# Vector-engine step ordering in the GAT kernel: a shared fence helper that carries the interleaved side work in decode, record making, the weighted sum and the wide-row passes

A Trainium2 kernel in raw Bass, reviewed for correctness before it was run.

## The reference

~~~python
import numpy as np
import jax
import jax.numpy as jnp
def _softmax(x, axis=-1):
    return jax.nn.softmax(x, axis=axis)
def _gelu(x):
    return jax.nn.gelu(x, approximate=True)
def _silu(x):
    return jax.nn.silu(x)
def _sigmoid(x):
    return jax.nn.sigmoid(x)
def _layernorm(x, axis=-1, eps=1e-5):
    m = jnp.mean(x, axis=axis, keepdims=True)
    v = jnp.var(x, axis=axis, keepdims=True)
    return (x - m) / jnp.sqrt(v + eps)
def _scatter_add(tgt, idx, src, axis=0):
    return tgt.at[idx].add(src)
def _segment_sum(src, seg, n):
    return jax.ops.segment_sum(src, seg, n)
kernel_name = 'mk_adj_preln_d1_adj_128_10e8f1'
def setup_inputs(seed: int = 0):
    np.random.seed(seed)
    _w = jnp.asarray
    def _rec_inputs():
        import jax
        import jax.numpy as jnp
        _gk = jax.random.key(seed)
        x = -0.000929 + 1 * jax.random.normal(jax.random.fold_in(_gk, 1), (8192, 128), jnp.float32)
        _a = jax.random.bernoulli(jax.random.fold_in(_gk, 2), 0.000488281, (8192, 8192))
        adj = _a.astype(jnp.int32)
        return x, adj
    x, adj = _rec_inputs()
    def _L0_gnn_setup():
        import jax, jax.numpy as jnp
        import numpy as np
        NEG_INF = -9000000000000000.0
        ALPHA = 0.2
        key = jax.random.key(seed)
        k1, k2, k3, k4 = jax.random.split(key, 4)
        N, F_in, F_out = (8192, 128, 128)
        x = jax.random.normal(k1, (N, F_in), dtype=jnp.float32)
        adj = jax.random.randint(k2, (N, N), 0, 2, dtype=jnp.int32)
        W = jax.random.normal(k3, (F_in, F_out), dtype=jnp.float32) * (1.0 / np.sqrt(F_in))
        a = jax.random.normal(k4, (2 * F_out, 1), dtype=jnp.float32) * (1.0 / np.sqrt(2 * F_out))
        return {'x': x, 'adj': adj, 'W': W, 'a': a}
    _L0_gnn_all = _L0_gnn_setup()
    _L0_gnn_in = {k: v for k, v in _L0_gnn_all.items() if k in ('W', 'a', )}
    del _L0_gnn_all
    return {
        "x": x,
        "adj": adj,
        "L0_gnn_W": _L0_gnn_in["W"],
        "L0_gnn_a": _L0_gnn_in["a"],
    }
def reference(x, adj, L0_gnn_W, L0_gnn_a):
    import jax
    import jax.numpy as jnp
    def _L0_gnn_ref(x, adj, W, a):
        import jax, jax.numpy as jnp
        import numpy as np
        NEG_INF = -9000000000000000.0
        ALPHA = 0.2
        h = x @ W
        F_out = h.shape[1]
        a_src = a[:F_out, 0]
        a_dst = a[F_out:, 0]
        s_src = h @ a_src
        s_dst = h @ a_dst
        e = jax.nn.leaky_relu(s_src[:, None] + s_dst[None, :], negative_slope=ALPHA)
        e = jnp.where(adj > 0, e, jnp.float32(NEG_INF))
        attention = jax.nn.softmax(e, axis=1)
        h_prime = attention @ h
        return h_prime
    h = jnp.maximum(_layernorm(x, axis=-1), 0.0)
    x = x + _L0_gnn_ref(h, adj, L0_gnn_W, L0_gnn_a)
    return x
_drawn_inputs = setup_inputs
def setup_inputs(seed=0):
    import zlib
    import numpy as np
    out = dict(_drawn_inputs(seed))
    spreads = {}
    factors = {}
    for name, (base, spread) in spreads.items():
        noise = np.random.default_rng([zlib.crc32(name.encode()), seed]).standard_normal(out[name].shape)
        drawn = base * np.exp(spread * noise) if base else spread * noise
        out[name] = jnp.asarray(drawn.astype(out[name].dtype))
    for name, factor in factors.items():
        out[name] = (out[name] * factor).astype(out[name].dtype)
    return out
~~~

## The kernel before

This version passed the check below.

Parts that the change does not touch are left out, as marked.

~~~python
import concourse.bass as bass
from concourse import mybir
from contextlib import ExitStack
P = 128
N = 8192
F = 128
TILES = N // P
QUARTER = TILES // 4
STAT_GROUPS = [(0, 8), (8, 16), (16, 32), (32, 48), (48, 64)]
FOUR = 4
FOURS = TILES // FOUR
BATCH = 2
BATCHES = TILES // BATCH
EARLY_MASKS = (2, 4, 7, 9, 11)
BUFS = 4
LOGITS_LAG = 2
SUM_LAG = 3
COUNT_LAG = 1
RECORD_LAG = 2
SUMS_LAG = 4
GROUP_ENDS = (9, 19, 31)
GROUPS = len(GROUP_ENDS)
GROUP_STARTS = (0, 10, 20)
LAST = BATCHES - 1
BY_TILE = (30, 31)
WORD_BANKS = ((6, 7), (0, 4))
BIT_COLS = 512
BITS = N // BIT_COLS
PARTS = 4
UNITS = BATCH * PARTS
PART = N // PARTS
PART_BITS = BITS // PARTS
STORE_RUNS = ((0, 5), (5, 10), (10, 14), (14, 15))
SLOTS = 8
OWN = 6
SHARED = SLOTS - OWN
COLUMNS = 2 * OWN + SHARED
WIDE = 16
ROW = F + 2
S_COL, D_COL = F, F + 1
MORE = WIDE - SLOTS
REC = MORE + 4
REC_S, REC_NODE, REC_ONE = MORE, MORE + 1, MORE + 2
SUMS = F + 2
EPS = 1e-5
ALPHA = 0.2
MASKED = 9e15
EXP_BIAS = 127 * BIT_COLS
MEAN_KEY = EXP_BIAS - 1
MAGIC = 0x5F3759DF
NEWTON_STEPS = 3
SKIP = 100000.0
# ... lines 53 to 68 left out
def gat_kernel(nc, x, adj, W, a, out):
    f32, bf16 = mybir.dt.float32, mybir.dt.bfloat16
    i32, u32 = mybir.dt.int32, mybir.dt.uint32
    ALU, ACT, AX = mybir.AluOpType, mybir.ActivationFunctionType, mybir.AxisListType
    table = nc.dram_tensor("table", (1 + N, ROW), f32).ap()
    mean_place, node_rows = table[0:1, :], table[1:1 + N, :]
    ctx = ExitStack()
    with ctx:
        def sb(name, shape, dt):
            return ctx.enter_context(nc.sbuf_tensor(name, shape, dt))
        def sem(name):
            return ctx.enter_context(nc.semaphore(name))
# ... lines 81 to 171 left out
        banks = ctx.enter_context(nc.psum_tensor("banks", [P, 8, 512], f32))
# ... lines 173 to 216 left out
        def _(sp):
            for k, (lo, hi) in enumerate(STAT_GROUPS):
                sp.dma_start(x_all[:, lo:hi, :].rearrange("p (q c) f -> p q (c f)", c=FOUR), x[lo * P:hi * P, :].rearrange("(q p c) f -> p q (c f)", p=P, c=FOUR)
                             ).then_inc(x_loaded[k], 16)
            def load_two(i, u):
# ... lines 222 to 227 left out
            def store_fours(lo, hi, group):
                sp.wait_ge(out_ready, hi * FOUR // BATCH)
                sp.dma_start(out[lo * FOUR * P:hi * FOUR * P, :].rearrange("(q p c) f -> p q (c f)", p=P, c=FOUR),
                             x_all[:, lo * FOUR:hi * FOUR, :].rearrange("p (q c) f -> p q (c f)", c=FOUR)
                             ).then_inc(out_stored[group], 16)
            def store_tiles(t, tiles, ready, group):
# ... lines 234 to 239 left out
            for lo, hi in STORE_RUNS:
                store_fours(lo, hi, group_of(lo * FOUR // BATCH))
            store_tiles((LAST - 1) * BATCH, BATCH, LAST, group_of(LAST))
            for b in range(BATCH):
# ... lines 244 to 263 left out
        def _(pool):
            nc.gpsimd.iota(diff, [[1, P]], base=0, channel_multiplier=-1).then_inc(iotas, 1)
            nc.gpsimd.iota(column, [[1, P]], base=1, channel_multiplier=0).then_inc(iotas, 1)
            nc.gpsimd.iota(node0[:], [[1, BATCH]], base=0, channel_multiplier=FOUR).then_inc(iotas, 1)
            nc.gpsimd.iota(key_parts[:, 0, :], [[0, 2], [1, 256]], base=0, channel_multiplier=0).then_inc(iotas, 1)
            nc.gpsimd.iota(key_parts[:, 1, :], [[1, 2], [0, 256]], base=0, channel_multiplier=0).then_inc(iotas, 1)
            nc.gpsimd.memset(w_x[:], 0.0).then_inc(iotas, 1)
            def normalize(g, par):
# ... lines 272 to 274 left out
                for b in (2, 3):
                    t = g * FOUR + b
                    ins = nc.gpsimd.tensor_scalar(normed[par][:, b], x_all[:, t, :], mv_all[:, t, 0:1], rstd[:, t:t + 1],
                                                  ALU.subtract, ALU.mult)
                ins.then_inc(normed_pool, 1)
            for g in range(FOURS):
# ... lines 281 to 294 left out
            def gather_batch(i):
# ... lines 296 to 298 left out
                if i == LAST:
                    pool.wait_ge(index_ready, indexed(i, 1))
                    gather(buf, 0, OWN, end_gathers_done[0])
                    pool.wait_ge(index_ready, indexed(i))
                    gather(buf, OWN, SLOTS, end_gathers_done[0])
                    gather(buf, SLOTS, COLUMNS, end_gathers_done[1])
                elif i in BY_TILE:
                    pool.wait_ge(index_ready, indexed(i, 1))
                    gather(buf, 0, OWN, gathers_done[buf])
                    pool.wait_ge(index_ready, indexed(i))
                    gather(buf, OWN, COLUMNS, gathers_done[buf])
                else:
                    pool.wait_ge(index_ready, indexed(i))
                    gather(buf, 0, COLUMNS, gathers_done[buf])
            def wide_gather(g):
                pool.wait_ge(w_index_ready, g + 1)
                for k in range(MORE):
                    nc.gpsimd.indirect_dma_start(
                        w_gathered[:, k, :], None, table, bass.IndirectOffsetOnAxis(w_index[:, g, k:k + 1], 0),
                        bounds_check=N, oob_is_err=False).then_inc(w_gathers, 16)
                nc.gpsimd.indirect_dma_start(
                    w_x[:, g, :], None, x, bass.IndirectOffsetOnAxis(w_index[:, g, MORE:MORE + 1], 0),
                    bounds_check=N - 1, oob_is_err=False).then_inc(w_gathers, 16)
            def wide_store(g):
                pool.wait_ge(out_stored[g], stores_in[g])
                pool.wait_ge(w_out_ready, g + 1)
                nc.gpsimd.indirect_dma_start(
                    out, bass.IndirectOffsetOnAxis(w_index[:, g, MORE:MORE + 1], 0), w_x[:, g, :], None,
                    bounds_check=N - 1, oob_is_err=False).then_inc(w_stored, 16)
            for i in range(BATCHES):
# ... lines 329 to 336 left out
        def _(act):
# ... lines 338 to 344 left out
            def normalize(g, par):
# ... lines 346 to 348 left out
                for b in (0, 1):
                    t = g * FOUR + b
                    ins = nc.scalar.activation(normed[par][:, b], tile_of(x_all, t), ACT.Identity,
                                               bias=nbias[:, bass.ds(t, 1)], scale=rstd[:, bass.ds(t, 1)])
# ... lines 353 to 359 left out
            def take_rows(g, par):
                act.wait_ge(projected, g + 1)
                nc.scalar.copy(rows_all[:, bass.ds(g * FOUR, FOUR), :].rearrange("p (u w) n -> p u (w n)", u=2),
                               banks[:, 2 + 2 * par:4 + 2 * par, 0:2 * ROW]).then_inc(rows_ready, 1)
            def project(g, par, first=False, last=False):
# ... lines 365 to 369 left out
            def store_rows(k):
                act.wait_ge(rows_ready, (k + 1) * (FOURS // 4))
                act.dma_start(node_rows[k * QUARTER * P:(k + 1) * QUARTER * P, :].rearrange("(q p c) n -> p q (c n)", p=P, c=FOUR),
                              rows_all[:, k * QUARTER:(k + 1) * QUARTER, :].rearrange("p (q c) n -> p q (c n)", c=FOUR)
                              ).then_inc(rows_stored[k], 16)
            def mask(i, u):
# ... lines 376 to 388 left out
            def softmax(i):
                act.wait_ge(logits_ready, i + 1)
                nc.scalar.activation(prob[:, i % 2], e2[:, i % 2], ACT.Exp).then_inc(exp_ready, 1)
            def softmax_tile(i, b):
                act.wait_ge(logits_ready, i + 1 + b)
                nc.scalar.activation(prob[:, i % 2, b], e2[:, i % 2, b], ACT.Exp).then_inc(exp_ready, 1)
            def wide_softmax(g):
                act.wait_ge(w_logits, g + 1)
                nc.scalar.activation(w_prob[:], w_score[:], ACT.Exp, bias=w_m[:, 0:1]).then_inc(w_exp, 1)
            for i in range(BATCHES):
                for u in range(len(EARLY_MASKS) if i == 0 else 0, UNITS):
# ... lines 400 to 421 left out
                        act.wait_ge(dn_tr, t * (TILES // 4) + j + 1)
                        nc.scalar.copy(e_blk, dense_e[:, bass.ds(j * (4 * P), 4 * P)].rearrange("p (b f) -> p b f", b=4)
                                       ).then_inc(dn_blk, 1)
                        act.wait_ge(dn_tr, t * (TILES // 4) + j + 2)
                        act.wait_ge(dn_mm, t * (TILES // 4) + j + 1)
                        nc.scalar.copy(p_t, banks[:, 4, :].rearrange("p (b f) -> p b f", b=4)).then_inc(dn_pt, 1)
        @block.vector
        def _(dve):
            done = Count(dve_step)
            def settled():
                dve.wait_ge(dve_step, done.value())
            v = nc.vector
            v.memset(ones[:], 1.0)
            v.memset(ones_b[:], 1.0)
            v.memset(zeros[:], 0.0)
            v.memset(wide_base[:], 1.0)
            v.memset(node_base[:], 0.0)
            v.memset(unfit_all[:], 0.0)
            v.memset(mean_row[:], 0.0)
            v.memset(unfit[:], 0.0)
            done.add(v.memset(minus_half[:], -0.5))
            dve.wait_ge(iotas, 6)
            v.tensor_scalar(ident[:], diff, 0.0, None, ALU.is_equal)
            v.tensor_scalar(before[:], diff, 0.0, None, ALU.is_gt)
            done.add(v.tensor_copy(column_1[:], column))
            settled()
            v.memset(rec[:], 1.0).then_inc(const_made, 1)
            def statistics(k):
                lo, hi = STAT_GROUPS[k]
# ... lines 451 to 462 left out
                square, factor = newton[:, 0, 0:hi - lo], newton[:, 1, 0:hi - lo]
                done.add(v.tensor_scalar(square.bitcast(i32), var_e[:, lo:hi].bitcast(i32), 1, None, ALU.arith_shift_right))
                settled()
                done.add(v.tensor_scalar(rstd[:, lo:hi].bitcast(i32), square.bitcast(i32), -1.0, float(MAGIC),
                                         ALU.mult, ALU.add))
                for _ in range(NEWTON_STEPS):
# ... lines 469 to 475 left out
                v.scalar_tensor_tensor(nbias[:, lo:hi], mv_all[:, lo:hi, 0], -1.0, rstd[:, lo:hi], ALU.mult, ALU.mult
                                       ).then_inc(rstd_ready, (hi - lo) // FOUR)
            for k in range(len(STAT_GROUPS)):
                statistics(k)
            for c in range(BITS):
                v.tensor_scalar(bit_ident[:, c], ident[:], float(1 << c) / 2, None, ALU.mult)
            done.add(v.tensor_scalar(key_tmp, key_parts[:, 0], ident[:, 0:1], 1.0 / BIT_COLS, ALU.mult, ALU.mult))
            settled()
            done.add(v.tensor_scalar(rest[:, 0], key_parts[:, 1], ident[:, 1:2], 256.0 / BIT_COLS, ALU.mult, ALU.mult))
            settled()
            done.add(v.tensor_tensor(key_tmp, key_tmp, rest[:, 0], ALU.add))
            settled()
            done.add(v.tensor_scalar(fence[:], ident[:, 2:3], -0.5, None, ALU.mult))
            settled()
            v.tensor_scalar(key_rows[:], key_tmp, fence[:, 0:1], None, ALU.add).then_inc(keys_made, 1)
            dve.wait_ge(relu_ready, FOURS)
            done.add(v.tensor_reduce(r_sum[:], r_sums[:], AX.X, ALU.add))
            settled()
            v.tensor_scalar(r_sum_cols[:], ones[:], r_sum[:, 0:1], None, ALU.mult).then_inc(r_summed, 1)
# ... lines 495 to 498 left out
            dve.wait_ge(w_ready, 1)
            done.add(v.memset(w_gathered[:], 0.0))
            dve.wait_ge(sd_ready, 1)
            def find_words(i, b):
                bank = banks[:, WORD_BANKS[i % 2][b]]
                dve.wait_ge(part_packed, i * UNITS + PARTS * (b + 1))
                done.add(v.max(words[:, b, 0:8], bank))
                settled()
                v.match_replace(rest[:, b], words[:, b, 0:8], bank, -float(1 << BITS)).then_inc(words_read, 1)
                dve.wait_ge(words_read, i * BATCH + b + 1)
                done.add(v.max(words[:, b, 8:16], rest[:, b]))
                settled()
            def decode(i, lo=0, hi=BATCH, beside=()):
                B, par = slice(lo, hi), i % BUFS
                beside = iter(beside)
                v.tensor_scalar(unfit[:, 0, B], words[:, B, WIDE - 1], float(1 << (BITS - 1)) - 1 + 1 / BIT_COLS, None, ALU.add)
                done.add(v.tensor_scalar(wi[0][:, B], words[:, B], float(BIT_COLS), None, ALU.mult))
                settled()
                next(beside, None)
                v.tensor_scalar(wi[1][:, B], wi[0][:, B], BIT_COLS - 1, None, ALU.bitwise_and)
                done.add(v.tensor_scalar(wi[2][:, B], wi[0][:, B], 9, None, ALU.arith_shift_right))
                settled()
                next(beside, None)
                done.add(v.tensor_scalar(wf[0][:, B], wi[2][:, B], float(1 << (BITS - 1)), None, ALU.add))
                settled()
                next(beside, None)
                v.tensor_scalar(wi[0][:, B], wf[0][:, B].bitcast(i32), 23, None, ALU.logical_shift_right)
                done.add(v.tensor_scalar(top_bit[:, B], wf[0][:, B].bitcast(i32), 0x7F800000, None, ALU.bitwise_and))
                settled()
                next(beside, None)
                v.scalar_tensor_tensor(cand[:, B, 0:WIDE], wi[0][:, B], float(BIT_COLS), wi[1][:, B], ALU.mult, ALU.add)
                done.add(v.tensor_tensor(wf[1][:, B], wf[0][:, B], top_bit[:, B].bitcast(f32), ALU.subtract))
                settled()
                next(beside, None)
                v.tensor_scalar(cand[:, B, 0:1], cand[:, B, 0:1], float(MEAN_KEY), None, ALU.max)
                v.tensor_scalar(wi[2][:, B], wf[1][:, B].bitcast(i32), 23, None, ALU.logical_shift_right)
                done.add(v.tensor_scalar(top_bit[:, B], wf[1][:, B].bitcast(i32), 0x7F800000, None, ALU.bitwise_and))
                settled()
                next(beside, None)
                v.tensor_tensor(wf[2][:, B], wf[1][:, B], top_bit[:, B].bitcast(f32), ALU.subtract)
                done.add(v.scalar_tensor_tensor(cand[:, B, WIDE:], wi[2][:, B], float(BIT_COLS), wi[1][:, B], ALU.mult, ALU.add))
                settled()
                next(beside, None)
                for b in range(lo, hi):
                    ins = v.max(top[:, b, 0:8], cand[:, b])
                done.add(ins)
                settled()
                next(beside, None)
                own = index[:, par, :].rearrange("p (b k) -> p b k", b=BATCH)[:, B, 0:OWN]
                v.tensor_scalar(skip[:, B], top[:, B, 0:SLOTS], float(MEAN_KEY), SKIP, ALU.is_lt, ALU.mult)
                if hi < BATCH:
                    done.add(v.tensor_scalar(valid[:, par, 0], top[:, 0, 0:SLOTS], float(MEAN_KEY), None, ALU.is_ge))
                    settled()
                    next(beside, None)
                    v.scalar_tensor_tensor(own, top[:, B, 0:OWN], -float(MEAN_KEY), skip[:, B, 0:OWN],
                                           ALU.add, ALU.add).then_inc(index_ready, 1)
                    v.scalar_tensor_tensor(mine[:, B], top[:, B, OWN:SLOTS], -float(MEAN_KEY), skip[:, B, OWN:SLOTS],
                                           ALU.add, ALU.add)
                else:
                    if lo == 0:
                        v.tensor_scalar(valid[:, par, 0], top[:, 0, 0:SLOTS], float(MEAN_KEY), None, ALU.is_ge)
                    v.tensor_scalar(valid[:, par, 1, SHARED:], top[:, 1, 0:OWN], float(MEAN_KEY), None, ALU.is_ge)
                    done.add(v.tensor_scalar(valid_b[:], top[:, 1, OWN:SLOTS], float(MEAN_KEY), None, ALU.is_ge))
                    settled()
                    next(beside, None)
                    v.scalar_tensor_tensor(own, top[:, B, 0:OWN], -float(MEAN_KEY), skip[:, B, 0:OWN],
                                           ALU.add, ALU.add)
                    v.scalar_tensor_tensor(mine[:, B], top[:, B, OWN:SLOTS], -float(MEAN_KEY), skip[:, B, OWN:SLOTS],
                                           ALU.add, ALU.add)
                    done.add(v.tensor_tensor(both[:], valid[:, par, 0, OWN:], valid_b[:], ALU.mult))
                    settled()
                    next(beside, None)
                    v.tensor_tensor(valid[:, par, 1, 0:SHARED], valid_b[:], both[:], ALU.subtract)
                    v.tensor_tensor(moved[:], both[:], top[:, 1, OWN:SLOTS], ALU.mult)
                    done.add(v.scalar_tensor_tensor(mine[:, 1], both[:], SKIP, mine[:, 1], ALU.mult, ALU.add))
                    settled()
                    next(beside, None)
                    v.tensor_tensor(index[:, par, OWN:SLOTS], mine[:, 0], mine[:, 1], ALU.min).then_inc(index_ready, 1)
                v.tensor_scalar(cand_half[:, B], cand[:, B], float(EXP_BIAS), 0.5, ALU.is_ge, ALU.subtract)
                v.tensor_reduce(unfit[:, 1, B], wf[2][:, B], AX.X, ALU.max)
                done.add(v.tensor_scalar(masked[:, par, B], valid[:, par, B], 1.0, MASKED, ALU.subtract, ALU.mult))
                settled()
                next(beside, None)
                v.tensor_reduce(unfit[:, 2, B], cand_half[:, B], AX.X, ALU.add)
                for b in range(lo, hi):
                    ins = v.match_replace(cand[:, b], top[:, b, 0:8], cand[:, b], 0.0)
                done.add(ins)
                settled()
                for b in range(lo, hi):
                    ins = v.max(top[:, b, 8:16], cand[:, b])
                done.add(ins)
                settled()
                for _ in beside:
                    done.add(v.memset(fence[:], 0.0))
                    settled()
            def make_records(i):
                ring = i % BUFS
                if i >= BUFS:
                    dve.wait_ge(records_added, i - BUFS + 1)
                last_two = slice(WIDE - SHARED, WIDE)
                v.tensor_tensor(ninth[:, 1:2], top[:, 1, SLOTS:SLOTS + 1], moved[:, 0:1], ALU.max)
                v.tensor_copy(ninth[:, 0:1], top[:, 0, SLOTS:SLOTS + 1])
                v.tensor_copy(rec[:, ring, 0, 0:MORE], top[:, 0, SLOTS:])
                v.tensor_copy(rec[:, ring, 1, 0:MORE - SHARED], top[:, 1, SLOTS:WIDE - SHARED])
                v.tensor_tensor(rec[:, ring, 1, MORE - SHARED:MORE], top[:, 1, last_two], moved[:], ALU.max)
                v.scalar_tensor_tensor(unfit[:, 4], top[:, 1, last_two], float(EXP_BIAS), both[:], ALU.is_ge, ALU.mult)
                v.tensor_copy(rec[:, ring, :, REC_S], sd_all[:, i * BATCH:(i + 1) * BATCH, 0])
                done.add(v.tensor_scalar(rec[:, ring, :, REC_NODE], node0[:], float(i // 2 * FOUR * P + i % 2 * BATCH), None, ALU.add))
                settled()
                v.tensor_scalar(is_wide[:, ring], ninth[:], float(EXP_BIAS), None, ALU.is_ge).then_inc(wide_flagged, 1)
                done.add(v.tensor_tensor(unfit_all[:], unfit_all[:], unfit[:], ALU.max))
            def place_wide(i):
                par = i % BUFS
                dve.wait_ge(wide_flagged, i + 1)
                dve.wait_ge(prefix_ready, i + 1)
                v.scalar_tensor_tensor(pos[:], banks[:, 2, 0:BATCH], wide_base[:, 0:1], is_wide[:, par], ALU.add, ALU.mult)
                yield
                v.tensor_tensor(wide_base[:], wide_base[:], banks[:, 2, BATCH:BATCH + 1], ALU.add)
                v.tensor_scalar(unfit[:, 3], pos[:], float(P), None, ALU.subtract)
                if i >= BUFS:
                    dve.wait_ge(sums_added, i - BUFS + 1)
# ... lines 620 to 626 left out
            def logits(i, lo=0, hi=BATCH):
                par, B, two = i % BUFS, slice(lo, hi), i % 2
                if i == LAST:
                    dve.wait_ge(end_gathers_done[0], 16 * SLOTS)
                    if hi == BATCH:
                        dve.wait_ge(end_gathers_done[1], 16 * OWN)
                else:
                    dve.wait_ge(gathers_done[par], 16 * COLUMNS * (i // BUFS + 1))
                for b in range(lo, hi):
                    v.tensor_scalar(e[:, b], g_view[par][b][:, :, D_COL], sd_all[:, i * BATCH + b, 0:1], None, ALU.add)
                yield
                v.scalar_tensor_tensor(e2[:, two, B], e[:, B], ALPHA, e[:, B], ALU.mult, ALU.max)
                yield
                v.tensor_tensor(e[:, B], e2[:, two, B], masked[:, par, B], ALU.add)
                yield
                v.tensor_reduce(max_sum[:, par, B, 0], e[:, B], AX.X, ALU.max)
                yield
                v.tensor_tensor(e2[:, two, B], e[:, B], max_sum[:, par, B, 0:1].to_broadcast([P, hi - lo, SLOTS]), ALU.subtract
                                ).then_inc(logits_ready, 1)
                yield
            def alone(steps):
                for _ in steps:
                    done.add(v.memset(fence[:], 0.0))
                    settled()
            def weighted_sum(i, lo=0, hi=BATCH, beside=()):
                par, B, two = i % BUFS, slice(lo, hi), i % 2
                beside = iter(beside)
                dve.wait_ge(exp_ready, i + 1 + (lo if i == LAST else 0))
                l4 = max_sum[:, par, B, 1]
                next(beside, None)
                done.add(v.tensor_reduce(l4, prob[:, two, B], AX.X, ALU.add))
                settled()
                next(beside, None)
                done.add(v.reciprocal(r4[:, B], l4))
                settled()
                next(beside, None)
                done.add(v.tensor_tensor(weight[:, B], prob[:, two, B], r4[:, B].unsqueeze(2).to_broadcast([P, hi - lo, SLOTS]), ALU.mult))
                at = [x_all[:, i * BATCH + b, :] for b in range(BATCH)]
                for k in range(SLOTS):
                    settled()
                    next(beside, None)
                    for b in range(lo, hi):
                        ins = v.scalar_tensor_tensor(at[b], g_view[par][b][:, k, 0:F], weight[:, b, k:k + 1], at[b],
                                                     ALU.mult, ALU.add)
                    if k < SLOTS - 1:
                        done.add(ins)
                ins.then_inc(out_ready, 1)
            def wide_index(g):
                dve.wait_ge(records_closed, g + 1)
                if g:
                    dve.wait_ge(w_out_ready, g)
                settled()
                v.tensor_copy(w_rec[:], banks[:, 3, 0:REC]).then_inc(records_read, 1)
                dve.wait_ge(records_read, g + 1)
                v.tensor_scalar(w_tmp[:, 0], w_rec[:, 0:MORE], float(EXP_BIAS), SKIP, ALU.is_lt, ALU.mult)
                v.tensor_scalar(w_valid[:], w_rec[:, 0:MORE], float(EXP_BIAS), None, ALU.is_ge)
                done.add(v.tensor_scalar(w_m[:, 0:1], w_rec[:, REC_ONE:REC_ONE + 1], -SKIP, SKIP, ALU.mult, ALU.add))
                settled()
                done.add(v.scalar_tensor_tensor(w_index[:, g, 0:MORE], w_rec[:, 0:MORE], -float(MEAN_KEY), w_tmp[:, 0],
                                                ALU.add, ALU.add))
                settled()
                v.tensor_tensor(w_index[:, g, MORE:MORE + 1], w_rec[:, REC_NODE:REC_NODE + 1], w_m[:, 0:1], ALU.add
                                ).then_inc(w_index_ready, 1)
            def wide_logits(g):
                dve.wait_ge(w_gathers, 16 * (MORE + 1) * (g + 1))
                settled()
                done.add(v.tensor_scalar(w_tmp[:, 0], w_gathered[:, :, D_COL], w_rec[:, REC_S:REC_S + 1], None, ALU.add))
                settled()
                done.add(v.scalar_tensor_tensor(w_tmp[:, 1], w_tmp[:, 0], ALPHA, w_tmp[:, 0], ALU.mult, ALU.max))
                settled()
                done.add(v.tensor_tensor(w_tmp[:, 0], w_tmp[:, 1], w_valid[:], ALU.mult))
                settled()
                done.add(v.tensor_scalar(w_tmp[:, 1], w_valid[:], 1.0, MASKED, ALU.subtract, ALU.mult))
                settled()
                done.add(v.tensor_tensor(w_score[:, 0:MORE], w_tmp[:, 0], w_tmp[:, 1], ALU.add))
                settled()
                dve.wait_ge(sums_closed, g + 1)
                sums = banks[:, sums_banks[g], 0:SUMS]
                done.add(v.tensor_copy(w_score[:, MORE:MORE + 1], sums[:, F:F + 1]))
                settled()
                v.tensor_reduce(w_m[:, 0:1], w_score[:], AX.X, ALU.max, negate=True).then_inc(w_logits, 1)
                done.add(v.scalar_tensor_tensor(w_first[:], w_x[:, g, :], -1.0, sums[:, 0:F], ALU.mult, ALU.add))
            def wide_sum(g):
                sums = banks[:, sums_banks[g], 0:SUMS]
                dve.wait_ge(w_exp, g + 1)
                settled()
                done.add(v.tensor_tensor(w_prob[:, MORE:MORE + 1], w_prob[:, MORE:MORE + 1], sums[:, F + 1:F + 2], ALU.mult))
                settled()
                done.add(v.tensor_reduce(w_m[:, 1:2], w_prob[:], AX.X, ALU.add))
                settled()
                done.add(v.tensor_scalar(w_m[:, 0:1], w_m[:, 1:2], 0.5, None, ALU.max))
                settled()
                done.add(v.reciprocal(w_m[:, 1:2], w_m[:, 0:1]))
                settled()
                done.add(v.tensor_scalar(w_prob[:], w_prob[:], w_m[:, 1:2], None, ALU.mult))
                settled()
                done.add(v.tensor_scalar(w_first[:], w_first[:], w_prob[:, MORE:MORE + 1], None, ALU.mult))
                for k in range(0, MORE, 2):
                    settled()
                    for j, part in ((k, w_x[:, g, :]), (k + 1, w_first[:])):
                        ins = v.scalar_tensor_tensor(part, w_gathered[:, j, 0:F], w_prob[:, j:j + 1], part,
                                                     ALU.mult, ALU.add)
                    done.add(ins)
                settled()
                v.tensor_tensor(w_x[:, g, :], w_x[:, g, :], w_first[:], ALU.add).then_inc(w_out_ready, 1)
            def wide_steps(i):
                for g in range(GROUPS - 1):
                    if i == GROUP_ENDS[g] + 2:
# ... lines 735 to 739 left out
            for i in range(LAST):
# ... lines 741 to 743 left out
                if i >= SUM_LAG:
                    weighted_sum(i - SUM_LAG, beside=logits(i - LOGITS_LAG))
                elif i >= LOGITS_LAG:
                    alone(logits(i - LOGITS_LAG))
                find_words(i, 1)
                decode(i, 1 if i in BY_TILE else 0, BATCH, beside=place_wide(i - COUNT_LAG) if i >= COUNT_LAG else ())
                make_records(i)
                wide_steps(i)
            find_words(LAST, 0)
            decode(LAST, 0, 1)
            weighted_sum(LAST - 3, beside=logits(LAST - 2))
            find_words(LAST, 1)
            decode(LAST, 1, BATCH, beside=place_wide(LAST - 1))
            make_records(LAST)
            alone(logits(LAST - 1))
            alone(place_wide(LAST))
            done.add(v.tensor_tensor(unfit_all[:], unfit_all[:], unfit[:], ALU.max))
            settled()
            done.add(v.tensor_reduce(unfit_top[:], unfit_all[:], AX.XY, ALU.max))
            settled()
            v.tensor_scalar(unfit_top[:], unfit_top[:], 0.0, None, ALU.is_gt).then_inc(unfit_ready, 1)
# ... lines 765 to 777 left out
            with dve.If(unfit_nodes > 0):
# ... lines 779 to 781 left out
                with dve.Fori(0, FOURS) as q:
                    for c in range(FOUR):
                        dve.wait_ge(dn_bcast, q * FOUR + (c + 1))
                        v.tensor_scalar(d_diag, ident[:], sd_all[:, q * FOUR + c, 1:2], None, ALU.mult).then_inc(dn_diag, 1)
                        dve.wait_ge(dn_bcast, q * FOUR + (c + 2))
                        v.tensor_copy(dense_d[:, bass.ds(q * (FOUR * P), FOUR * P)].rearrange("p (n c) -> p n c", c=FOUR)[:, :, c],
                                      banks[:, 4, 0:P]).then_inc(dn_row, 1)
                dve.wait_ge(dn_row, TILES + 1)
                v.memset(d_diag, 0.0).then_inc(dn_row, 1)
                with dve.Fori(0, TILES) as t:
# ... lines 792 to 800 left out
                    dense_settled()
                    dense.add(v.scalar_tensor_tensor(dense_e, dense_e, ALPHA, dense_e, ALU.mult, ALU.max))
                    dense_settled()
                    dense.add(v.tensor_tensor(dense_e, dense_e, dense_m, ALU.mult))
                    dense_settled()
                    dense.add(v.tensor_scalar(dense_m, dense_m, 1.0, MASKED, ALU.subtract, ALU.mult))
                    dense_settled()
                    dense.add(v.tensor_tensor(dense_e, dense_e, dense_m, ALU.add))
                    dense_settled()
                    v.tensor_reduce(cols[:, 0:1], dense_e, AX.X, ALU.max, negate=True).then_inc(dn_max, 1)
                    dve.wait_ge(dn_exp, t + 1)
                    dense.add(v.reciprocal(cols[:, 2:3], cols[:, 1:2]))
                    dense_settled()
                    dve.wait_ge(dn_sum, t + 1)
                    dve.wait_ge(dn_out, 16 * t + 16)
                    v.scalar_tensor_tensor(o_row, banks[:, 5, 0:F], cols[:, 2:3], x_row, ALU.mult, ALU.add).then_inc(dn_o, 1)
                    dense.add(v.memset(fence[:], 0.0))
        @block.tensor
        def _(pe):
# ... lines 820 to 827 left out
            def transpose_rows(g, par):
                pe.wait_ge(normed_act, g + 1)
                pe.wait_ge(normed_pool, g + 1)
                if not among_first_two(g):
                    pe.wait_ge(relu_ready, g - 1)
                for b in range(FOUR):
                    ins = nc.tensor.transpose(banks[:, par, b * P:(b + 1) * P], normed[par][:, b], ident[:])
                ins.then_inc(transposed, 1)
            def project(g, par):
                pe.wait_ge(relu_ready, g + 1)
                if not among_first_two(g):
                    pe.wait_ge(rows_ready, g - 1)
                for b in range(FOUR):
                    at = b % 2 * ROW
                    ins = mm(banks[:, 2 + 2 * par + b // 2, at:at + ROW], relu_t[par][:, b], w_ext[:], start=True, stop=True)
# ... lines 843 to 856 left out
            def pack(i, u):
# ... lines 858 to 866 left out
                for c in range(PART_BITS):
                    ins = mm(bank, bit_ident[:, h * PART_BITS + c], mask_buf[:, u, c * BIT_COLS:(c + 1) * BIT_COLS],
                             start=False, stop=(h == PARTS - 1 and c == PART_BITS - 1))
                ins.then_inc(part_packed, 1)
# ... lines 871 to 882 left out
            def add_records(i):
# ... lines 884 to 888 left out
                for b in range(BATCH):
                    ins = mm(banks[:, 3, 0:REC], one_hot[:, i % BUFS, b], rec[:, i % BUFS, b], start=False, stop=False)
                ins.then_inc(records_added, 1)
                if i in GROUP_ENDS:
                    add_zeros(records, start=False, stop=True).then_inc(records_closed, 1)
            def add_sums(i):
                group = group_of(i)
                if i in GROUP_STARTS:
                    if sums_banks[group] in sums_banks[:group]:
                        pe.wait_ge(w_out_ready, sums_banks.index(sums_banks[group]) + 1)
                    add_zeros(sums[group], start=True, stop=False)
                pe.wait_ge(out_ready, i + 1 + (BATCH - 1 if i == LAST else 0))
                bank = sums_banks[group]
# ... lines 902 to 905 left out
                if i in GROUP_ENDS:
                    add_zeros(sums[group], start=False, stop=True).then_inc(sums_closed, 1)
            def add_zeros(region, start, stop):
                return mm(region, ones[:], zeros[:, 0:region.shape[1]], start=start, stop=stop)
            records = banks[:, 3, 0:REC]
            sums = [banks[:, bank, 0:SUMS] for bank in sums_banks]
            for i in range(BATCHES):
                pack(i, 0)
# ... lines 914 to 961 left out
def kernel(**inputs):
# ... lines 963 to 967 left out
    for name in ("x", "adj", "L0_gnn_W", "L0_gnn_a"):
        arrays[f"in_{name}"] = np.ascontiguousarray(inputs[name])
        args.append(nc.dram_tensor(f"in_{name}", arrays[f"in_{name}"].shape,
                                   mybir.dt.from_np(arrays[f"in_{name}"].dtype), kind="ExternalInput").ap())
    args.append(nc.dram_tensor("out", (N, F), mybir.dt.float32, kind="ExternalOutput").ap())
# ... lines 973 to 975 left out
~~~

## The change

The change replaces the repeated "increment on the last operation, wait, advance the side generator" sequence with one helper, `fenced(beside)`. The helper issues the next step of the interleaved work, then a tiny memset of `fence` that increments `dve_step`, and waits for that memset. One short instruction thus closes both the main operation and the side step before dependent work starts. The arithmetic and the cross-engine signals stay as they were.

~~~diff
--- before.py
+++ after.py
@@ -430,8 +430,12 @@
             done = Count(dve_step)
             def settled():
                 dve.wait_ge(dve_step, done.value())
             v = nc.vector
+            def fenced(beside=iter(())):
+                next(beside, None)
+                done.add(v.memset(fence[:], 0.0))
+                settled()
             v.memset(ones[:], 1.0)
             v.memset(ones_b[:], 1.0)
             v.memset(zeros[:], 0.0)
             v.memset(wide_base[:], 1.0)
@@ -511,87 +515,70 @@
             def decode(i, lo=0, hi=BATCH, beside=()):
                 B, par = slice(lo, hi), i % BUFS
                 beside = iter(beside)
                 v.tensor_scalar(unfit[:, 0, B], words[:, B, WIDE - 1], float(1 << (BITS - 1)) - 1 + 1 / BIT_COLS, None, ALU.add)
-                done.add(v.tensor_scalar(wi[0][:, B], words[:, B], float(BIT_COLS), None, ALU.mult))
-                settled()
-                next(beside, None)
+                v.tensor_scalar(wi[0][:, B], words[:, B], float(BIT_COLS), None, ALU.mult)
+                fenced(beside)
                 v.tensor_scalar(wi[1][:, B], wi[0][:, B], BIT_COLS - 1, None, ALU.bitwise_and)
-                done.add(v.tensor_scalar(wi[2][:, B], wi[0][:, B], 9, None, ALU.arith_shift_right))
-                settled()
-                next(beside, None)
-                done.add(v.tensor_scalar(wf[0][:, B], wi[2][:, B], float(1 << (BITS - 1)), None, ALU.add))
-                settled()
-                next(beside, None)
+                v.tensor_scalar(wi[2][:, B], wi[0][:, B], 9, None, ALU.arith_shift_right)
+                fenced(beside)
+                v.tensor_scalar(wf[0][:, B], wi[2][:, B], float(1 << (BITS - 1)), None, ALU.add)
+                fenced(beside)
                 v.tensor_scalar(wi[0][:, B], wf[0][:, B].bitcast(i32), 23, None, ALU.logical_shift_right)
-                done.add(v.tensor_scalar(top_bit[:, B], wf[0][:, B].bitcast(i32), 0x7F800000, None, ALU.bitwise_and))
-                settled()
-                next(beside, None)
+                v.tensor_scalar(top_bit[:, B], wf[0][:, B].bitcast(i32), 0x7F800000, None, ALU.bitwise_and)
+                fenced(beside)
                 v.scalar_tensor_tensor(cand[:, B, 0:WIDE], wi[0][:, B], float(BIT_COLS), wi[1][:, B], ALU.mult, ALU.add)
-                done.add(v.tensor_tensor(wf[1][:, B], wf[0][:, B], top_bit[:, B].bitcast(f32), ALU.subtract))
-                settled()
-                next(beside, None)
+                v.tensor_tensor(wf[1][:, B], wf[0][:, B], top_bit[:, B].bitcast(f32), ALU.subtract)
+                fenced(beside)
                 v.tensor_scalar(cand[:, B, 0:1], cand[:, B, 0:1], float(MEAN_KEY), None, ALU.max)
                 v.tensor_scalar(wi[2][:, B], wf[1][:, B].bitcast(i32), 23, None, ALU.logical_shift_right)
-                done.add(v.tensor_scalar(top_bit[:, B], wf[1][:, B].bitcast(i32), 0x7F800000, None, ALU.bitwise_and))
-                settled()
-                next(beside, None)
+                v.tensor_scalar(top_bit[:, B], wf[1][:, B].bitcast(i32), 0x7F800000, None, ALU.bitwise_and)
+                fenced(beside)
                 v.tensor_tensor(wf[2][:, B], wf[1][:, B], top_bit[:, B].bitcast(f32), ALU.subtract)
-                done.add(v.scalar_tensor_tensor(cand[:, B, WIDE:], wi[2][:, B], float(BIT_COLS), wi[1][:, B], ALU.mult, ALU.add))
-                settled()
-                next(beside, None)
+                v.scalar_tensor_tensor(cand[:, B, WIDE:], wi[2][:, B], float(BIT_COLS), wi[1][:, B], ALU.mult, ALU.add)
+                fenced(beside)
                 for b in range(lo, hi):
-                    ins = v.max(top[:, b, 0:8], cand[:, b])
-                done.add(ins)
-                settled()
-                next(beside, None)
+                    v.max(top[:, b, 0:8], cand[:, b])
+                fenced(beside)
                 own = index[:, par, :].rearrange("p (b k) -> p b k", b=BATCH)[:, B, 0:OWN]
                 v.tensor_scalar(skip[:, B], top[:, B, 0:SLOTS], float(MEAN_KEY), SKIP, ALU.is_lt, ALU.mult)
                 if hi < BATCH:
-                    done.add(v.tensor_scalar(valid[:, par, 0], top[:, 0, 0:SLOTS], float(MEAN_KEY), None, ALU.is_ge))
-                    settled()
-                    next(beside, None)
+                    v.tensor_scalar(valid[:, par, 0], top[:, 0, 0:SLOTS], float(MEAN_KEY), None, ALU.is_ge)
+                    fenced(beside)
                     v.scalar_tensor_tensor(own, top[:, B, 0:OWN], -float(MEAN_KEY), skip[:, B, 0:OWN],
                                            ALU.add, ALU.add).then_inc(index_ready, 1)
                     v.scalar_tensor_tensor(mine[:, B], top[:, B, OWN:SLOTS], -float(MEAN_KEY), skip[:, B, OWN:SLOTS],
                                            ALU.add, ALU.add)
                 else:
                     if lo == 0:
                         v.tensor_scalar(valid[:, par, 0], top[:, 0, 0:SLOTS], float(MEAN_KEY), None, ALU.is_ge)
                     v.tensor_scalar(valid[:, par, 1, SHARED:], top[:, 1, 0:OWN], float(MEAN_KEY), None, ALU.is_ge)
-                    done.add(v.tensor_scalar(valid_b[:], top[:, 1, OWN:SLOTS], float(MEAN_KEY), None, ALU.is_ge))
-                    settled()
-                    next(beside, None)
+                    v.tensor_scalar(valid_b[:], top[:, 1, OWN:SLOTS], float(MEAN_KEY), None, ALU.is_ge)
+                    fenced(beside)
                     v.scalar_tensor_tensor(own, top[:, B, 0:OWN], -float(MEAN_KEY), skip[:, B, 0:OWN],
                                            ALU.add, ALU.add)
                     v.scalar_tensor_tensor(mine[:, B], top[:, B, OWN:SLOTS], -float(MEAN_KEY), skip[:, B, OWN:SLOTS],
                                            ALU.add, ALU.add)
-                    done.add(v.tensor_tensor(both[:], valid[:, par, 0, OWN:], valid_b[:], ALU.mult))
-                    settled()
-                    next(beside, None)
+                    v.tensor_tensor(both[:], valid[:, par, 0, OWN:], valid_b[:], ALU.mult)
+                    fenced(beside)
                     v.tensor_tensor(valid[:, par, 1, 0:SHARED], valid_b[:], both[:], ALU.subtract)
                     v.tensor_tensor(moved[:], both[:], top[:, 1, OWN:SLOTS], ALU.mult)
-                    done.add(v.scalar_tensor_tensor(mine[:, 1], both[:], SKIP, mine[:, 1], ALU.mult, ALU.add))
-                    settled()
-                    next(beside, None)
+                    v.scalar_tensor_tensor(mine[:, 1], both[:], SKIP, mine[:, 1], ALU.mult, ALU.add)
+                    fenced(beside)
                     v.tensor_tensor(index[:, par, OWN:SLOTS], mine[:, 0], mine[:, 1], ALU.min).then_inc(index_ready, 1)
                 v.tensor_scalar(cand_half[:, B], cand[:, B], float(EXP_BIAS), 0.5, ALU.is_ge, ALU.subtract)
                 v.tensor_reduce(unfit[:, 1, B], wf[2][:, B], AX.X, ALU.max)
-                done.add(v.tensor_scalar(masked[:, par, B], valid[:, par, B], 1.0, MASKED, ALU.subtract, ALU.mult))
-                settled()
-                next(beside, None)
+                v.tensor_scalar(masked[:, par, B], valid[:, par, B], 1.0, MASKED, ALU.subtract, ALU.mult)
+                fenced(beside)
                 v.tensor_reduce(unfit[:, 2, B], cand_half[:, B], AX.X, ALU.add)
                 for b in range(lo, hi):
-                    ins = v.match_replace(cand[:, b], top[:, b, 0:8], cand[:, b], 0.0)
-                done.add(ins)
-                settled()
+                    v.match_replace(cand[:, b], top[:, b, 0:8], cand[:, b], 0.0)
+                fenced()
                 for b in range(lo, hi):
-                    ins = v.max(top[:, b, 8:16], cand[:, b])
-                done.add(ins)
-                settled()
+                    v.max(top[:, b, 8:16], cand[:, b])
+                fenced()
                 for _ in beside:
-                    done.add(v.memset(fence[:], 0.0))
-                    settled()
+                    fenced()
             def make_records(i):
                 ring = i % BUFS
                 if i >= BUFS:
                     dve.wait_ge(records_added, i - BUFS + 1)
@@ -602,10 +589,10 @@
                 v.tensor_copy(rec[:, ring, 1, 0:MORE - SHARED], top[:, 1, SLOTS:WIDE - SHARED])
                 v.tensor_tensor(rec[:, ring, 1, MORE - SHARED:MORE], top[:, 1, last_two], moved[:], ALU.max)
                 v.scalar_tensor_tensor(unfit[:, 4], top[:, 1, last_two], float(EXP_BIAS), both[:], ALU.is_ge, ALU.mult)
                 v.tensor_copy(rec[:, ring, :, REC_S], sd_all[:, i * BATCH:(i + 1) * BATCH, 0])
-                done.add(v.tensor_scalar(rec[:, ring, :, REC_NODE], node0[:], float(i // 2 * FOUR * P + i % 2 * BATCH), None, ALU.add))
-                settled()
+                v.tensor_scalar(rec[:, ring, :, REC_NODE], node0[:], float(i // 2 * FOUR * P + i % 2 * BATCH), None, ALU.add)
+                fenced()
                 v.tensor_scalar(is_wide[:, ring], ninth[:], float(EXP_BIAS), None, ALU.is_ge).then_inc(wide_flagged, 1)
                 done.add(v.tensor_tensor(unfit_all[:], unfit_all[:], unfit[:], ALU.max))
             def place_wide(i):
                 par = i % BUFS
@@ -645,22 +632,19 @@
                                 ).then_inc(logits_ready, 1)
                 yield
             def alone(steps):
                 for _ in steps:
-                    done.add(v.memset(fence[:], 0.0))
-                    settled()
+                    fenced()
             def weighted_sum(i, lo=0, hi=BATCH, beside=()):
                 par, B, two = i % BUFS, slice(lo, hi), i % 2
                 beside = iter(beside)
                 dve.wait_ge(exp_ready, i + 1 + (lo if i == LAST else 0))
                 l4 = max_sum[:, par, B, 1]
                 next(beside, None)
-                done.add(v.tensor_reduce(l4, prob[:, two, B], AX.X, ALU.add))
-                settled()
-                next(beside, None)
-                done.add(v.reciprocal(r4[:, B], l4))
-                settled()
-                next(beside, None)
+                v.tensor_reduce(l4, prob[:, two, B], AX.X, ALU.add)
+                fenced(beside)
+                v.reciprocal(r4[:, B], l4)
+                fenced(beside)
                 done.add(v.tensor_tensor(weight[:, B], prob[:, two, B], r4[:, B].unsqueeze(2).to_broadcast([P, hi - lo, SLOTS]), ALU.mult))
                 at = [x_all[:, i * BATCH + b, :] for b in range(BATCH)]
                 for k in range(SLOTS):
                     settled()
@@ -679,48 +663,48 @@
                 v.tensor_copy(w_rec[:], banks[:, 3, 0:REC]).then_inc(records_read, 1)
                 dve.wait_ge(records_read, g + 1)
                 v.tensor_scalar(w_tmp[:, 0], w_rec[:, 0:MORE], float(EXP_BIAS), SKIP, ALU.is_lt, ALU.mult)
                 v.tensor_scalar(w_valid[:], w_rec[:, 0:MORE], float(EXP_BIAS), None, ALU.is_ge)
-                done.add(v.tensor_scalar(w_m[:, 0:1], w_rec[:, REC_ONE:REC_ONE + 1], -SKIP, SKIP, ALU.mult, ALU.add))
-                settled()
-                done.add(v.scalar_tensor_tensor(w_index[:, g, 0:MORE], w_rec[:, 0:MORE], -float(MEAN_KEY), w_tmp[:, 0],
-                                                ALU.add, ALU.add))
-                settled()
+                v.tensor_scalar(w_m[:, 0:1], w_rec[:, REC_ONE:REC_ONE + 1], -SKIP, SKIP, ALU.mult, ALU.add)
+                fenced()
+                v.scalar_tensor_tensor(w_index[:, g, 0:MORE], w_rec[:, 0:MORE], -float(MEAN_KEY), w_tmp[:, 0],
+                                                ALU.add, ALU.add)
+                fenced()
                 v.tensor_tensor(w_index[:, g, MORE:MORE + 1], w_rec[:, REC_NODE:REC_NODE + 1], w_m[:, 0:1], ALU.add
                                 ).then_inc(w_index_ready, 1)
             def wide_logits(g):
                 dve.wait_ge(w_gathers, 16 * (MORE + 1) * (g + 1))
                 settled()
-                done.add(v.tensor_scalar(w_tmp[:, 0], w_gathered[:, :, D_COL], w_rec[:, REC_S:REC_S + 1], None, ALU.add))
-                settled()
-                done.add(v.scalar_tensor_tensor(w_tmp[:, 1], w_tmp[:, 0], ALPHA, w_tmp[:, 0], ALU.mult, ALU.max))
-                settled()
-                done.add(v.tensor_tensor(w_tmp[:, 0], w_tmp[:, 1], w_valid[:], ALU.mult))
-                settled()
-                done.add(v.tensor_scalar(w_tmp[:, 1], w_valid[:], 1.0, MASKED, ALU.subtract, ALU.mult))
-                settled()
-                done.add(v.tensor_tensor(w_score[:, 0:MORE], w_tmp[:, 0], w_tmp[:, 1], ALU.add))
-                settled()
+                v.tensor_scalar(w_tmp[:, 0], w_gathered[:, :, D_COL], w_rec[:, REC_S:REC_S + 1], None, ALU.add)
+                fenced()
+                v.scalar_tensor_tensor(w_tmp[:, 1], w_tmp[:, 0], ALPHA, w_tmp[:, 0], ALU.mult, ALU.max)
+                fenced()
+                v.tensor_tensor(w_tmp[:, 0], w_tmp[:, 1], w_valid[:], ALU.mult)
+                fenced()
+                v.tensor_scalar(w_tmp[:, 1], w_valid[:], 1.0, MASKED, ALU.subtract, ALU.mult)
+                fenced()
+                v.tensor_tensor(w_score[:, 0:MORE], w_tmp[:, 0], w_tmp[:, 1], ALU.add)
+                fenced()
                 dve.wait_ge(sums_closed, g + 1)
                 sums = banks[:, sums_banks[g], 0:SUMS]
-                done.add(v.tensor_copy(w_score[:, MORE:MORE + 1], sums[:, F:F + 1]))
-                settled()
+                v.tensor_copy(w_score[:, MORE:MORE + 1], sums[:, F:F + 1])
+                fenced()
                 v.tensor_reduce(w_m[:, 0:1], w_score[:], AX.X, ALU.max, negate=True).then_inc(w_logits, 1)
                 done.add(v.scalar_tensor_tensor(w_first[:], w_x[:, g, :], -1.0, sums[:, 0:F], ALU.mult, ALU.add))
             def wide_sum(g):
                 sums = banks[:, sums_banks[g], 0:SUMS]
                 dve.wait_ge(w_exp, g + 1)
                 settled()
-                done.add(v.tensor_tensor(w_prob[:, MORE:MORE + 1], w_prob[:, MORE:MORE + 1], sums[:, F + 1:F + 2], ALU.mult))
-                settled()
-                done.add(v.tensor_reduce(w_m[:, 1:2], w_prob[:], AX.X, ALU.add))
-                settled()
-                done.add(v.tensor_scalar(w_m[:, 0:1], w_m[:, 1:2], 0.5, None, ALU.max))
-                settled()
-                done.add(v.reciprocal(w_m[:, 1:2], w_m[:, 0:1]))
-                settled()
-                done.add(v.tensor_scalar(w_prob[:], w_prob[:], w_m[:, 1:2], None, ALU.mult))
-                settled()
+                v.tensor_tensor(w_prob[:, MORE:MORE + 1], w_prob[:, MORE:MORE + 1], sums[:, F + 1:F + 2], ALU.mult)
+                fenced()
+                v.tensor_reduce(w_m[:, 1:2], w_prob[:], AX.X, ALU.add)
+                fenced()
+                v.tensor_scalar(w_m[:, 0:1], w_m[:, 1:2], 0.5, None, ALU.max)
+                fenced()
+                v.reciprocal(w_m[:, 1:2], w_m[:, 0:1])
+                fenced()
+                v.tensor_scalar(w_prob[:], w_prob[:], w_m[:, 1:2], None, ALU.mult)
+                fenced()
                 done.add(v.tensor_scalar(w_first[:], w_first[:], w_prob[:, MORE:MORE + 1], None, ALU.mult))
                 for k in range(0, MORE, 2):
                     settled()
                     for j, part in ((k, w_x[:, g, :]), (k + 1, w_first[:])):
~~~

## The check

The check is the build for the chip, then a run in the instruction-level simulator with its race detector on. The run must end, and the outputs must be finite and agree with the reference within bounds. The ways it can end:

A. it passes
B. a data race: two accesses to the same memory (SBUF, PSUM or DRAM) that nothing orders, a PSUM bank conflict among them
C. a semaphore race: a wait that different increments can meet, or an increment or clear that is not ordered with a wait and can change what the wait sees
D. deadlock or hang: instructions wait on each other for ever, whether the build finds the cycle, the simulator stops, or the run times out
E. NaN or inf turns up in an output or on the way
F. wrong values: finite, but they differ from the reference by more than the check allows
G. a read of memory that was never written or still holds another tile's data, or an access out of bounds
H. the build refuses the kernel: no space, an operand or instruction that the hardware rules do not allow, or a check of the builder such as low-precision accumulation
I. the chip stops the program with an error

## The review, before the run

**What a fence covers.** `fenced` issues `next(beside, None)`, then `done.add(v.memset(fence[:], 0.0))`, then `settled()`. The old code already relied on a later Vector instruction's increment covering earlier ones: `wi[1]` carried no increment and `wi[2]` did. Everything issued before the memset is therefore settled. The helper is sound only if two steps of one generator never fall between the same two fences.

**decode beside place_wide.** Every `next` is now inside `fenced`, so there is one step per fence. Step 0 moves ahead of the first fence, but `find_words` ends in `settled()`, and `wide_base` and `is_wide` date from the previous trip. `pos` is written in step 0 and read in step 1, with a fence between. The tail `for _ in beside: fenced()` also fences after each step. Safe.

**decode's own chain.** `wi`, `wf`, `top_bit`, `cand`, `top`, `skip`, `valid`, `both` and `mine` keep a fence wherever they had a wait. `index_ready` still follows the fence after `skip` or `mine`. Safe.

**make_records, wide_index, wide_logits, wide_sum.** Each wait becomes one fence, with no generator involved. `w_first` still uses `done.add`, and the loop opens with `settled()`. Safe.

**Counts.** Each replaced `done.add` becomes one memset with one `done.add`, so `dve_step` totals and wait values agree. The default `iter(())` is exhausted and shared harmlessly. `fence` was last read by `key_rows`, and the Vector engine's wait on `keys_made` covers that read.

**Deadlock.** Side steps move by at most one segment. `prefix_ready` and `sums_added` concern earlier batches, and `gathers_done` is waited on at the same place as before. No new cycle appears.

**weighted_sum beside logits: the least trustworthy place.** The bare `next(beside, None)` before the reduction remains, and `fenced(beside)` after the reduction advances the generator again. At i = 3, `weighted_sum(0, beside=logits(1))` now issues:

1. Step 0: `v.tensor_scalar(e[:, b], g_view[par][b][:, :, D_COL], ...)` for b = 0, 1.
2. `v.tensor_reduce(l4, prob[:, two, B], AX.X, ALU.add)`, with no increment.
3. Step 1: `v.scalar_tensor_tensor(e2[:, two, B], e[:, B], ALPHA, e[:, B], ...)`.
4. The fence memset, then the wait.

Step 1 reads all of `e[:, 0:2]`, which step 0 has just written, and no semaphore wait lies between them. In the old order, `done.add` on the reduction followed by `settled()` separated the two. This recurs at every `weighted_sum` call given a logits generator.

Both instructions are on the Vector engine, but program order does not settle a read after a write there. The Trainium skill's "VectorE: DVE Perf Modes" says the drain between operations does not make such a read safe without a semaphore. It also reports that one intervening operation removed the stale read on silicon, and the reduction is such an operation. That is a timing observation and gives the detector no ordering edge.

The rest of the kernel treats a wait as necessary even with operations between. The `at[b]` accumulation alternates two tiles and still calls `settled()` for every k. `find_words` waits on `words_read` for its own `match_replace`.

Later steps are clean. Step 2 shares a segment with the reciprocal and follows the first fence. Step 3 follows the `settled()` after `weight`. For `e2`, the `exp_ready` wait covers the Scalar engine's earlier read of that slot.

**Shapes, memory, numerics.** Operands, dtypes and formulas are unchanged. If the simulator executes in order, the values are right, so an ordering report should come before any wrong result.

A 0.12, B 0.80, C 0.01, D 0.02, E 0.01, F 0.02, G 0.01, H 0.01, I 0.00

Forecast: B

## The result

The version failed with a data race.

~~~text
RaceCondition: Single-core race (core 0)
READ(e) without proper synchronization with prior op WRITE(e) which is DVE instruction #454, but this READ is only synchronized with DVE instructions through #453.
Prior Instruction I-3657 : DVE TensorScalarPtr wait:S[gathers_done1]>=224 out=[dt.float32@e_set:[[16, 128], [1, 8]]] in=[dt.float32@gathered_set+2209:[[8320, 128], [130, 8]], dt.float32@sd_all_set+4:[[128, 128], [1, 1]]] op0=AluOpType.add reverse0=False op1=AluOpType.bypass reverse1=False apply_transpose=False is_tensor_scalar_addr=False is_scalar_tensor_tensor=False is_tensor_tensor_scan=False negate_second_output=False 
Current Instruction I-3660 : DVE TensorScalarPtr out=[dt.float32@e2_set+16:[[32, 128], [1, 16]]] in=[dt.float32@e_set:[[16, 128], [1, 16]], 0.2, dt.float32@e_set:[[16, 128], [1, 16]]] op0=AluOpType.mult reverse0=False op1=AluOpType.max reverse1=False apply_transpose=False is_tensor_scalar_addr=False is_scalar_tensor_tensor=True is_tensor_tensor_scan=False negate_second_output=False 
~~~

## The repair

A later version passed the same check. Against the failing version:

~~~diff
--- before.py
+++ after.py
@@ -633,19 +633,18 @@
                 yield
             def alone(steps):
                 for _ in steps:
                     fenced()
             def weighted_sum(i, lo=0, hi=BATCH, beside=()):
                 par, B, two = i % BUFS, slice(lo, hi), i % 2
                 beside = iter(beside)
                 dve.wait_ge(exp_ready, i + 1 + (lo if i == LAST else 0))
                 l4 = max_sum[:, par, B, 1]
-                next(beside, None)
                 v.tensor_reduce(l4, prob[:, two, B], AX.X, ALU.add)
                 fenced(beside)
                 v.reciprocal(r4[:, B], l4)
                 fenced(beside)
                 done.add(v.tensor_tensor(weight[:, B], prob[:, two, B], r4[:, B].unsqueeze(2).to_broadcast([P, hi - lo, SLOTS]), ALU.mult))
                 at = [x_all[:, i * BATCH + b, :] for b in range(BATCH)]
                 for k in range(SLOTS):
                     settled()
                     next(beside, None)
~~~

## Why

**The fault.** Three lines of `weighted_sum` cause it together:

- the bare `next(beside, None)` after `l4 = max_sum[:, par, B, 1]`;
- `v.tensor_reduce(l4, prob[:, two, B], AX.X, ALU.add)`, which no longer increments `dve_step`;
- `fenced(beside)`, which advances the generator before it issues its memset and wait.

In the old code the side step came after each wait: `next`, reduction with `done.add`, `settled()`, `next`. In the helper it comes before the wait. Steps 1 and 2, which the helper now issues, therefore moved one segment earlier, but the leading `next` stayed. Steps 0 and 1 of `logits` ended up in one segment.

**The message, counted out.** The prior instruction waits for `S[gathers_done1]>=224`. `COLUMNS` is 2·6 + 2 = 14, so `16 * COLUMNS * (i // BUFS + 1)` is 224 only when `i // BUFS` is 0. With `par` equal to 1, that is `logits(1)`. Its scalar is at `sd_all_set+4`, which is tile 2, so b = 0. The reader writes `e2_set+16`, which is slot `two` = 1 of 2·8 columns. In the loop, `logits(1)` is passed at i = 3, as `weighted_sum(0, beside=logits(1))`.

The order there is:

1. I-3657 writes `e[:, 0]`, columns 0 to 7 of `e`.
2. The same step writes `e[:, 1]` for b = 1.
3. The reduction into `l4` runs.
4. I-3660 reads all 16 columns of `e` and writes `e2`.
5. The fence memset is issued, and only then comes the wait.

The two instructions between the numbers 3657 and 3660 fit items 2 and 3. I-3660 is printed without a wait. The write is DVE instruction #454 and the read is synchronized only through #453, so no wait since the write covers it. By the code, the pair at b = 1 is equally uncovered; the message names the write at b = 0.

**The repair.** It deletes one line, the bare `next(beside, None)`. Step 0 then goes out in the `fenced(beside)` after the reduction, and step 1 in the one after the reciprocal. The memset and wait of the first fence lie between the write of `e` and its read. Step 2 goes out at k = 0, after the fence that closed step 1 and after `settled()` for `weight`. Steps 3 and 4 follow at k = 1 and k = 2, each behind its own `settled()`. The loop offers eight advances, so the generator still runs to its end.

This is a cure. A semaphore wait now separates producer and consumer, and no check is relaxed. The price is that `logits_ready` fires at k = 2, one pass later than in the failing version and in the version before the change. The cost in time is not shown.

**What had nothing to do with it.** The conversions in `decode`, `make_records`, `wide_index`, `wide_logits` and `wide_sum` are unchanged in the version that passed. `decode` had no bare `next` in front of its first operation, so the same helper fitted there.

**Not settled.** The run does not show whether the failing version would have given right values, since the detector ended it first.

## On a chip

The Trainium skill's page "VectorE: DVE Perf Modes" reports stale reads on trn2 between two consecutive Vector operations with no semaphore, and reports that one intervening operation removed them. Here the reduction lies between the last write of `e` and its read, so harm on a chip looks unlikely but is not excluded by any stated guarantee. This pattern was not run on a chip.

## The review in hindsight

The review was right, down to the call and the trip. What decided it was listing the issue order of `weighted_sum(0, beside=logits(1))` and seeing that "Step 1 reads all of `e[:, 0:2]`, which step 0 has just written, and no semaphore wait lies between them." It got there by first stating what the helper needs, that two steps of one generator never fall between the same two fences, and then testing each caller against it. That separated `decode`, with every `next` inside the helper, from `weighted_sum`, which kept a bare one. It also declined to count the reduction as an ordering edge, which the tool confirmed.

One supporting example is weak. The review says the kernel waits "even with operations between" and cites `find_words`. There the wait on `words_read` directly follows the `match_replace`, so nothing lies between. The `at[b]` example does support the point, and the conclusion did not depend on the other.

## What to carry to other kernels

When a refactor moves a generator's advance from after a wait to before it, write out the issue order at every caller and check that at most one step falls between two waits. A leading advance that was right under the old order can become a second step in the same segment under the new one. A compute instruction between a write and a read on the Vector engine is no ordering: the race detector asks for a wait or an explicit drain that covers the write, even within one engine.
